# A change to a kernel

A Trainium2 kernel in raw Bass. Each change is traced through the code before it is run; then its result is given, and at the end why.

## The inputs

From the reference program:

~~~python
kernel_name = 'mk_perceiver_d1_seqx_r4_73dd31'
~~~

The reference program's inputs, by name, type and shape:

~~~text
x: float32 [1, 128, 512]
ctx_2048: float32 [1, 12544, 512]
mask_BxS2_ff1: float32 [1, 12544]
L0_xattn_Wq: float32 [512, 512]
L0_xattn_bq: float32 [512]
L0_xattn_Wk: float32 [512, 512]
L0_xattn_bk: float32 [512]
L0_xattn_Wv: float32 [512, 512]
L0_xattn_bv: float32 [512]
L0_xattn_Wqf: float32 [64, 32]
L0_xattn_Wkf: float32 [64, 32]
L0_xattn_Wo: float32 [512, 512]
L0_xattn_bo: float32 [512]
L0_attn_w_qkv: float32 [1536, 512]
L0_attn_w_swiglu: float32 [4096, 512]
L0_attn_w_out: float32 [512, 2048]
L0_ffn_w_router: float32 [2, 512]
L0_ffn_w_fc: float32 [2, 2048, 512]
L0_ffn_w_proj: float32 [2, 512, 2048]
~~~

## The kernel

This version passes the check below. Parts that the changes do not touch are left out, as marked.

~~~python
import concourse.bass as bass
from concourse import mybir
from contextlib import ExitStack
P = 128
D = 512
KC = D // P
NH = 16
HD = D // NH
FD = 64
NF = NH * FD
S_CTX = 12544
HALF = 256
CHUNK = 2 * HALF
TILES = CHUNK // P
NH_CTX = S_CTX // HALF
LAST = NH_CTX // 2
LAST_TILES = NH_CTX % 2 * (HALF // P)
NT = S_CTX // P
GRP = P // HD
GF = GRP * FD
NPAIR = NF // P
PAIR = 2 * HD
JOBS = 4
DFF = 2048
LN_EPS = 1e-5
RMS_EPS = 1.1920929e-07
DEN_EPS = 1e-8
CUM_EPS = 1e-6
SWI_HALF = KC * DFF
QKV_AT, SWI_AT = 0, KC * 3 * D
EARLY = SWI_AT + SWI_HALF
PIECE = 1024
NPIECE = EARLY // PIECE
STAGE = EARLY - 8 * PIECE
def perceiver_kernel(nc, x_in, ctx_in, mask_in, wq_in, bq_in, wk_in, bk_in, wv_in, bv_in, bdq_in, bdk_in,
                     bo_in, wo_in, early_in, swib_in, wout_in, wr_in, fc_in, proj_in, ident_in, tri_in, out):
    f32, f32r = mybir.dt.float32, mybir.dt.float32r
    ALU, ACT, AX = mybir.AluOpType, mybir.ActivationFunctionType, mybir.AxisListType
    ctx = ExitStack()
    with ctx:
        def sb(name, shape, dt=f32, where=ctx):
            return where.enter_context(nc.sbuf_tensor(name, shape, dt))
        def sem(name):
            return ctx.enter_context(nc.semaphore(name))
# ... lines 45 to 48 left out
        bias_cols = sb("bias_cols", [P, 2 * KC])
        qf_T = sb("qf_T", [P, NPAIR, P])
        ksum_acc = sb("ksum_acc", [P, NF])
        stat = sb("stat", [P, 32])
        moments = sb("moments", [P, 2, 6])
        half = sb("half", [P, 1])
        rms_eps = sb("rms_eps", [P, 1])
        ones = sb("ones", [P, PAIR])
        den = sb("den", [P, NH])
        rden = sb("rden", [P, NH])
# ... lines 59 to 68 left out
        bd = sb("bd", [P, 2, P], f32r, phase)
        keys_2 = sb("keys_2", [P, 2, NPAIR, CHUNK], f32r, phase)
        fb = sb("fb", [P, 2, 2, P], f32, phase)
        kf = sb("kf", [P, 2, NPAIR, P], f32, phase)
        kf_2 = sb("kf_2", [P, 2, NPAIR, 2, P], f32r, phase)
        v_2 = sb("v_2", [P, 2, NPAIR, 2, PAIR], f32r, phase)
        phase.close()
        kv_parts = sb("kv_parts", [P, NPAIR, 2, P])
        kv_k = sb("kv_k", [P, NPAIR, PAIR])
        ksum_k = sb("ksum_k", [P, NPAIR, PAIR])
        bv = sb("bv", [P, D])
        bo = sb("bo", [P, D])
        tri = sb("tri", [P, P])
        w_o = sb("w_o", [P, KC, D])
        w_out = sb("w_out", [P, DFF // P, D])
        fc0 = sb("fc0", [P, KC, DFF])
        swi_b = sb("swi_b", [P, SWI_HALF])
        att = sb("att", [P, D])
        act_T = sb("act_T", [P, KC, P])
        x1 = sb("x1", [P, D])
        eq = sb("eq", [P, D])
        gate = sb("gate", [P, 2, D])
        hid = sb("hid", [P, 2, D])
        z1 = hid[:, 0, :]
        hid_T = sb("hid_T", [P, KC, P])
        wexp = kv_parts[:, 0:2, :, :].rearrange("p j x f -> p (j x f)")
        wval = kv_parts[:, 2:4, :, :].rearrange("p j x f -> p (j x f)")
        rcum = kv_parts[:, 4:6, :, :].rearrange("p j x f -> p (j x f)")
        hid_T2 = [hid_T, kv_parts[:, 0:2, :, :].rearrange("p j x f -> p (j x) f")]
        w_qkv = early[:, QKV_AT:SWI_AT].rearrange("p (k n) -> p k n", k=KC)
        swi_a = early[:, SWI_AT:EARLY]
        w_swi = [x.rearrange("p (k n) -> p k n", k=KC) for x in (swi_a, swi_b[:, :])]
        proj0 = swi_a.rearrange("p (k n) -> p k n", n=D)
        fc1 = swi_b[:, :].rearrange("p (k n) -> p k n", k=KC)
        def staged(at, n):
            return early[:, STAGE + at:STAGE + at + n]
        wq = staged(0, KC * D).rearrange("p (k n) -> p k n", k=KC)
        wk_raw = staged(KC * D, KC * D).rearrange("p (m k n) -> p m k n", m=KC, k=KC)
        ctx_raw_b = early[:, 0:KC * HALF].rearrange("p (k t) -> p k t", k=KC)
        wv_raw = staged(2 * KC * D, KC * D).rearrange("p (k n) -> p k n", k=KC)
        z0 = staged(3 * KC * D, D)
        z0_T = staged(3 * KC * D + D, D).rearrange("p (k t) -> p k t", k=KC)
        q_T = staged(3 * KC * D + 2 * D, D).rearrange("p (k t) -> p k t", k=KC)
        bdq = staged(3 * KC * D + 3 * D, GF)
        bdk = staged(3 * KC * D + 3 * D + GF, P)
        def bank(name):
            return ctx.enter_context(nc.psum_tensor(name, [P, 512], f32))
        k_bank = bank("k_bank")
        v_bank = bank("v_bank")
        f_ps = [bank("f_ps0"), bank("f_ps1")]
        kv_ps = ctx.enter_context(nc.psum_tensor("kv_ps", [P, NPAIR, 2, P], f32))
        kv_bank = [kv_ps[:, 2 * b:2 * b + 2, :, :].rearrange("p a b c -> p (a b c)") for b in range(4)]
        k_first = [k_bank, v_bank, kv_bank[2], kv_bank[3]]
        k_ps, v_ps = [k_bank[:, :], v_bank[:, :]], [kv_bank[1], kv_bank[2]]
        turn_ps = [kv_bank[3], f_ps[1]]
        o_ps = [v_bank[:, 0:D // 2], kv_bank[1][:, 0:D // 2]]
        half_ps = [kv_bank[0][:, 0:D // 2], kv_bank[3][:, 0:D // 2]]
        num_ps, den_ps = kv_bank[0], v_bank
        x_loaded = sem("x_loaded")
        ident_loaded = sem("ident_loaded")
        wk_loaded = [sem(f"wk_loaded{i}") for i in range(3)]
        ctxa_loaded = [sem("ctxa_loaded0"), sem("ctxa_loaded1")]
        bdk_loaded = sem("bdk_loaded")
        bias_loaded = sem("bias_loaded")
        wq_loaded = sem("wq_loaded")
        wv_loaded = sem("wv_loaded")
        mask_loaded = sem("mask_loaded")
        ctx_loaded = sem("ctx_loaded")
        ctxb_loaded = sem("ctxb_loaded")
        early_loaded = sem("early_loaded")
        tail_small_loaded = sem("tail_small_loaded")
        swib_loaded = sem("swib_loaded")
        wout_loaded = sem("wout_loaded")
        wo_loaded = sem("wo_loaded")
        fc0_loaded = sem("fc0_loaded")
        proj0_loaded = sem("proj0_loaded")
        fc1_loaded = sem("fc1_loaded")
        proj1_loaded = sem("proj1_loaded")
        out_stored = sem("out_stored")
        consts_set = sem("consts_set")
        chain = sem("vector_chain")
        var_ready = sem("var_ready")
        rstd_ready = sem("rstd_ready")
        square_eps = sem("square_eps")
        rms_ready = sem("rms_ready")
        wk_hi_ready = sem("wk_hi_ready")
        wk_lo_ready = sem("wk_lo_ready")
        bd_hi_ready = sem("bd_hi_ready")
        bd_lo_ready = sem("bd_lo_ready")
        wv_hi_ready = sem("wv_hi_ready")
        wv_lo_ready = sem("wv_lo_ready")
        z0_ready = sem("z0_ready")
        z0T_done = sem("z0T_done")
        z0T_ready = sem("z0T_ready")
        q_done = sem("q_done")
        q_ready = sem("q_ready")
        qf_done = sem("qf_done")
        qf_ready = sem("qf_ready")
        ctx_hi_ready = sem("ctx_hi_ready")
        ctx_lo_ready = sem("ctx_lo_ready")
        ctx3_loaded = sem("ctx3_loaded")
        ctx0_hi_ready = sem("ctx0_hi_ready")
        ctx0_lo_ready = sem("ctx0_lo_ready")
        k_done = sem("k_done")
        k_hi_ready = sem("k_hi_ready")
        k_lo_ready = sem("k_lo_ready")
        v_done = sem("v_done")
        v_hi_ready = sem("v_hi_ready")
# ... lines 177 to 192 left out
        ksum_ready = sem("ksum_ready")
        den_done = sem("den_done")
        num_done = sem("num_done")
        act_ready = sem("act_ready")
        actT_done = sem("actT_done")
        actT_ready = sem("actT_ready")
        o_done = sem("o_done")
        qkv_done = sem("qkv_done")
        squares_ready = sem("squares_ready")
        gateq_ready = sem("gateq_ready")
        expk_ready = sem("expk_ready")
        wval_ready = sem("wval_ready")
        cum_done = sem("cum_done")
        g_done = sem("g_done")
        u_done = sem("u_done")
# ... lines 208 to 223 left out
        def _(sp):
            def load_wk(i):
                sp.dma_start(wk_raw[:, wk_parts[i], :, :], wk_in[:, wk_parts[i], :, :]).then_inc(wk_loaded[i], 16)
# ... lines 227 to 237 left out
            def load_half(h):
                sp.wait_ge(ctx_lo_ready, 2 * h - 4)
                sp.dma_start(ctx_raw[:, :, :], ctx_in[h, :, :, :]).then_inc(ctx_loaded, 16)
# ... lines 241 to 255 left out
            sp.dma_start(bo[:, :], bo_in).then_inc(tail_small_loaded, 16)
            sp.dma_start(tri[:, :], tri_in).then_inc(tail_small_loaded, 16)
            sp.dma_start(w_router[:, :, :], wr_in).then_inc(tail_small_loaded, 16)
            sp.wait_ge(kv_done, NT + 1)
# ... lines 260 to 270 left out
            for b in range(2):
                cols = slice(b * D // 2, (b + 1) * D // 2)
                sp.wait_ge(out_ready, b + 1)
                sp.dma_start(out[0, :, cols], hid[:, 0, cols]).then_inc(out_stored, 16)
            sp.wait_ge(out_stored, 32)
        @block.gpsimd
        def _(pool):
# ... lines 278 to 280 left out
            def rstd(n, col, m):
                pool.wait_ge(var_ready, n)
                pool.tensor_tensor(stat[:, col:col + m], stat[:, col:col + m],
                                   half[:, 0:1].to_broadcast([P, m]), ALU.pow).then_inc(rstd_ready, 1)
            def split_ctx_low(g, s, t, raw=ctx_raw):
                pool.wait_ge(ctx_hi_ready, g - TILES + 1)
                cols = slice(t * P, (t + 1) * P)
                pool.tensor_tensor(ctx_lo[:, s, :, cols], raw[:, :, t % 2 * P:(t % 2 + 1) * P],
                                   ctx_hi[:, s, :, cols].bitcast(f32), ALU.subtract).then_inc(ctx_lo_ready, 1)
            def add_features(n, t, first=False):
                pool.wait_ge(kf_ready, n + 1)
                pool.wait_ge(consts_set, 3) if first else pool.wait_ge(ksum_added, n)
                pool.tensor_tensor(ksum_acc[:, :].rearrange("p (j f) -> p j f", f=P),
                                   ksum_acc[:, :].rearrange("p (j f) -> p j f", f=P), kf[:, t % 2, :, :], ALU.add)\
                    .then_inc(ksum_added, 1)
            def period(c, s, splits=TILES):
                n = TILES * c
                for t in range(TILES):
                    if t < splits:
                        split_ctx_low(n + 2 * TILES + t, s, t)
                    add_features(n + t, t)
# ... lines 302 to 318 left out
            pool.memset(kv_k[:, :, :], 0.0).then_inc(kv_zero, 1)
            pool.memset(ksum_k[:, :, :], 0.0).then_inc(kv_zero, 1)
            pool.wait_ge(tail_small_loaded, 16 * 4)
            pool.wait_ge(den_left, 1)
            pool.tensor_tensor(att[:, :].rearrange("p (h e) -> p h e", h=NH),
                               bv[:, :].rearrange("p (h e) -> p h e", h=NH),
                               den[:, :].unsqueeze(2).to_broadcast([P, NH, HD]), ALU.mult).then_inc(bv_den_ready, 1)
            rstd(2, 8, 2)
            for i in range(2):
                pool.wait_ge(squares_ready, i + 1)
                pool.tensor_tensor(stat[:, 10 + i:11 + i], stat[:, 10 + i:11 + i], rms_eps[:, :], ALU.add)\
                    .then_inc(square_eps, 1)
                pool.wait_ge(square_eps, i + 1)
                pool.tensor_tensor(stat[:, 10 + i:11 + i], stat[:, 10 + i:11 + i], half[:, 0:1], ALU.pow)\
                    .then_inc(rms_ready, 1)
            rstd(3, 8, 1)
        @block.scalar
        def _(act):
            act.wait_ge(consts_set, 1)
            act.activation(stat[:, 31:32], half[:, :], ACT.Copy)
            act.dma_start(bias_cols[:, 0:KC], bq_in).then_inc(bias_loaded, 16)
            act.dma_start(bias_cols[:, KC:2 * KC], bk_in).then_inc(bias_loaded, 16)
# ... lines 341 to 343 left out
            def split_ctx_high(h, s, t):
                act.wait_ge(ctx_loaded, 16 * (h - 2))
                split_tile_high(s, t)
            def split_tile_high(s, t, raw=ctx_raw):
                act.activation(ctx_hi[:, s, :, t * P:(t + 1) * P], raw[:, :, t % 2 * P:(t % 2 + 1) * P], ACT.Copy)\
                   .then_inc(ctx_hi_ready, 1)
            def keys_high(c, s, m, src, n):
                act.wait_ge(k_done, KC * c + m + 1)
                for h in range(2):
                    rows = slice(PAIR * h, PAIR * (h + 1))
                    act.activation(keys_2[rows, s, 2 * m + h, 0:n], src[rows, 0:n], ACT.Identity,
                                   bias=bias_cols[rows, KC + m:KC + m + 1]).then_inc(k_hi_ready, 1)
            def values_high(n, t, first, bank=v_bank):
                act.wait_ge(v_done, n + 1)
                if not first:
                    act.wait_ge(kv_done, n - 1)
                act.activation(v_2[:, t % 2, :, 0, :], bank[:, :].rearrange("p (j e) -> p j e", e=PAIR),
                               ACT.Copy).then_inc(v_hi_ready, 1)
            def features_share(n, i, first):
                job = JOBS * n + i
                act.wait_ge(f_done, job + 1)
                if not (first and i < 2):
                    act.wait_ge(fsum_ready, job - 1)
                act.activation(fb[:, i % 2, :, :], f_ps[i % 2][:, :].rearrange("p (j x f) -> p j x f", j=2, x=2)
                               [:, :, 1, :], ACT.Copy).then_inc(fb_ready, 1)
            def features_high(n, t):
                act.wait_ge(kf_ready, n + 1)
                act.activation(kf_2[:, t % 2, :, 0, :], kf[:, t % 2, :, :], ACT.Copy).then_inc(kf_hi_ready, 1)
            def features_high_last(b):
                act.wait_ge(kf_ready, NT + b)
                js = slice(b * NPAIR // 2, (b + 1) * NPAIR // 2)
                act.activation(kf_2[:, 1, js, 0, :], kf[:, 1, js, :], ACT.Copy).then_inc(kf_hi_ready, 1)
            def tile(n, t, first=False, keys=(), splits=()):
                features_share(n, 0, first and t == 0)
                if not (first and t == 0):
                    features_high(n - 1, t - 1)
                features_share(n, 1, first and t == 0)
                values_high(n, t, first)
                for x in splits:
                    split_ctx_high(*x)
                features_share(n, 2, False)
                features_share(n, 3, False)
                for k in keys:
                    keys_high(*k)
            def tile_last(n, t):
                features_share(n, 0, False)
                features_high(n - 1, t - 1)
                for i in (1, 2):
                    features_share(n, i, False)
                values_high(n, t, False, k_bank if t else v_bank)
                features_share(n, 3, False)
            def period(c, s, splits=TILES, keys=CHUNK):
                n = TILES * c
                for t in range(TILES):
                    tile(n + t, t, keys=((c + 1, 1 - s, t, k_bank, keys),),
                         splits=((2 * c + 4 + t // 2, s, t),) if t < splits else ())
            def split_wk_high(i):
                act.wait_ge(wk_loaded[i], 16)
                act.activation(wk_hi[:, wk_parts[i], :, :], wk_raw[:, wk_parts[i], :, :], ACT.Copy).then_inc(wk_hi_ready, 1)
            def split_ctx0_high(i):
                raw, ks, at = ctx0_parts[i]
                act.activation(ctx_hi[:, 0, ks, at:at + HALF], raw[:, ks, :], ACT.Copy).then_inc(ctx0_hi_ready, 1)
# ... lines 406 to 443 left out
            for h in range(2):
                rows, cols = slice(FD * h, FD * (h + 1)), slice(HD * h, HD * (h + 1))
                last = act.activation(ksum_k[rows, :, cols],
                                      v_bank[rows, :].rearrange("p (j e) -> p j e", e=PAIR)[:, :, cols], ACT.Copy)
            last.then_inc(ksum_ready, 1)
            act.wait_ge(kv_done, NT)
            for b in range(2):
                act.activation(kv_parts[:, 2 * b:2 * b + 2, :, :], kv_ps[:, 2 * b:2 * b + 2, :, :], ACT.Copy)\
                   .then_inc(kv_left[0], 1)
            act.wait_ge(den_done, 1)
            act.activation(den[:, :], den_ps[:, :].rearrange("p (h e) -> p h e", h=NH)[:, :, 0], ACT.Copy)\
               .then_inc(den_left, 1)
            act.wait_ge(qkv_done, 1)
            act.activation(eq[:, :], k_ps[1], ACT.Square, scale=D ** -0.5, accum_out=stat[:, 10:11])\
               .then_inc(squares_ready, 1)
            act.wait_ge(rms_ready, 1)
            act.activation(wexp, k_ps[1], ACT.Exp, scale=stat[:, 10:11]).then_inc(expk_ready, 1)
            act.wait_ge(qkv_done, 2)
            act.wait_ge(squares_ready, 1)
            act.activation(eq[:, :], k_ps[0], ACT.Square, scale=D ** -0.5, accum_out=stat[:, 11:12])\
               .then_inc(squares_ready, 1)
            act.wait_ge(squares_ready, 2)
            act.wait_ge(rms_ready, 2)
            act.activation(eq[:, :], k_ps[0], ACT.Sigmoid, scale=stat[:, 11:12]).then_inc(gateq_ready, 1)
            for n in range(DFF // D):
                act.wait_ge(g_done, n + 1)
# ... lines 470 to 481 left out
        def _(pe):
            def three(out_ps, st_hi, st_lo, mv_hi, mv_lo, start, stop, **kw):
                pe.matmul(out_ps, st_lo, mv_hi, start=start, stop=False, **kw)
                pe.matmul(out_ps, st_hi, mv_lo, start=False, stop=False, **kw)
                return pe.matmul(out_ps, st_hi, mv_hi, start=False, stop=stop, **kw)
            def keys_0(m, b, first=False):
                cols = slice(b * HALF, (b + 1) * HALF)
                for k in range(KC):
                    if first and k % 2 == 0:
                        pe.wait_ge(ctx0_lo_ready, 2 * b + k // 2 + 1)
                    last = three(k_first[m][:, cols], wk_hi[:, m, k, :], wk_lo[:, m, k, :], ctx_hi[:, 0, k, cols],
                                 ctx_lo[:, 0, k, cols], k == 0, k == KC - 1)
                if b == 1:
                    last.then_inc(k_done, 1)
            def keys(c, s, m, jobs, n=CHUNK):
                pe.wait_ge(ctx_lo_ready, TILES * (c - 1) + n // P)
                pe.wait_ge(k_lo_ready, 2 * (KC * c + m))
                for k in range(KC):
                    last = three(k_bank[:, 0:n], wk_hi[:, m, k, :], wk_lo[:, m, k, :],
                                 ctx_hi[:, s, k, 0:n], ctx_lo[:, s, k, 0:n], k == 0, k == KC - 1)
                    if k == KC - 1:
                        last.then_inc(k_done, 1)
                    if k % 2 == 0:
                        feature_job(*jobs[k // 2])
            def value_step(n, s, t, k, bank=v_bank):
                last = three(bank[:, :], ctx_hi[:, s, k, t * P:(t + 1) * P], ctx_lo[:, s, k, t * P:(t + 1) * P],
                             wv_hi[:, k, :], wv_lo[:, k, :], k == 0, k == KC - 1)
                if k == KC - 1:
                    last.then_inc(v_done, 1)
            def values(n, s, t, jobs):
                pe.wait_ge(v_lo_ready, n)
                for k in range(KC):
                    value_step(n, s, t, k)
                    if k % 2 == 0:
                        feature_job(*jobs[k // 2])
            def values_last(n, s, t, jobs):
                pe.wait_ge(v_lo_ready, n - t)
                if t == 1:
                    pe.wait_ge(k_lo_ready, 2 * KC * (LAST + 1))
                for k in range(KC):
                    value_step(n, s, t, k, k_bank if t else v_bank)
                    feature_job(*jobs[k])
                    if t == 1 and k in (1, 2):
                        if k == 1:
                            pe.wait_ge(v_lo_ready, NT - 1)
                            pe.wait_ge(ksum_added, NT - LAST_TILES)
                        feature_sums(0, k - 1)
            def values_0(jobs):
# ... lines 530 to 535 left out
                pe.wait_ge(q_ready, 1)
                for j in range(NPAIR):
                    last = pe.matmul(kv_bank[j // 4][:, (j % 4) * P:(j % 4 + 1) * P], bdq[:, (j % 2) * P:(j % 2 + 1) * P],
                                     q_T[:, j // 2, :], start=True, stop=True)
                    if j % 4 == 3:
                        last.then_inc(qf_done, 1)
                feature_job(*jobs[1])
                value_step(0, 0, 0, 3)
            def feature_job(c, s, n, t, i, first=False):
                if t == 0:
                    pe.wait_ge(k_lo_ready, 2 * (KC * c + i + 1))
                if not (first and t == 0 and i < 2):
                    pe.wait_ge(fsum_ready, JOBS * n + i - 1)
                for j in (2 * i, 2 * i + 1):
                    last = pe.matmul(f_ps[i % 2][:, (j % 2) * 2 * P:(j % 2 + 1) * 2 * P],
                                     keys_2[:, s, j, t * P:(t + 1) * P], bd[:, :, :].rearrange("p x f -> p (x f)"),
                                     start=True, stop=True)
                last.then_inc(f_done, 1)
            def key_values(n, t, first=False):
                pe.wait_ge(v_lo_ready, n + 1)
                pe.wait_ge(kf_lo_ready, n + 1)
                for j in range(NPAIR):
                    last = key_value(j, t, first and j % 2 == 0, False)
                last.then_inc(kv_done, 1)
            def key_value(j, t, start, stop):
                return pe.matmul(kv_ps[:, j, :, :].rearrange("p x f -> p (x f)"),
                                 v_2[:, t % 2, j, :, :].rearrange("p x e -> p (x e)"),
                                 kf_2[:, t % 2, j, :, :].rearrange("p x f -> p (x f)"),
                                 start=start, stop=stop, skip_group_check=True)
            def feature_sums(part, b):
                for j in range(b * NPAIR // 2, (b + 1) * NPAIR // 2):
                    last = pe.matmul(v_bank[:, j * PAIR:(j + 1) * PAIR],
                                     kf[:, part - 1, j, :] if part else ksum_acc[:, j * P:(j + 1) * P], ones[:, :],
                                     start=part == 0 and j == 0, stop=part == LAST_TILES, skip_group_check=True)
                return last
            def period_0():
                for t in range(TILES):
                    jobs = [(0, 0, t, t, i, True) for i in range(JOBS)]
                    if t == 0:
                        values_0(jobs)
# ... lines 576 to 583 left out
            def period(c, s, n_keys=CHUNK):
                n = TILES * c
                for t in range(TILES):
                    jobs = [(c, s, n + t, t, i) for i in range(JOBS)]
                    values(n + t, s, t, jobs[0:2])
                    keys(c + 1, 1 - s, t, jobs[2:4], n_keys)
                    key_values(n + t - 1, t + 1)
            def period_last(c, s):
                n = TILES * c
                for t in range(LAST_TILES):
                    values_last(n + t, s, t, [(c, s, n + t, t, i) for i in range(JOBS)])
                    key_values(n + t - 1, t + 1)
                for b in range(2):
                    feature_sums(1, b)
                for b in range(2):
                    pe.wait_ge(kf_ready, NT + b)
                    last = feature_sums(2, b)
                last.then_inc(ksumT_done, 1)
                pe.wait_ge(v_lo_ready, NT)
                for b in range(2):
                    pe.wait_ge(kf_lo_ready, NT + b)
                    for j in range(b * NPAIR // 2, (b + 1) * NPAIR // 2):
                        last = key_value(j, 1, False, True)
                    last.then_inc(kv_done, 1)
            def keep_warm(n, by=None, of=None):
                for _ in range(n):
                    pe.matmul(k_bank[:, :], ident[:, :] if by is None else by, x_sb[:, :] if of is None else of,
                              start=True, stop=True)
            def transposes(ps, src):
                for k in range(KC):
                    last = pe.transpose(ps[:, k * P:(k + 1) * P], src[:, k * P:(k + 1) * P], ident[:, :])
                return last
            def rows(ps, act_t, w, at, start=True, stop=True, turned=0, n=D):
                for k in range(KC):
                    if turned and k % 2 == 0:
                        pe.wait_ge(actT_ready, 2 * turned - 1 + k // 2)
                    last = pe.matmul(ps, act_t[:, k, :], w[:, k, at:at + n], start=start and k == 0,
                                     stop=stop and k == KC - 1)
                return last
            pe.wait_ge(consts_set, 3)
            keep_warm(3, ksum_acc[:, 0:P], ksum_acc[:, 0:D])
            for m in range(KC):
                if m < 3:
                    pe.wait_ge(wk_lo_ready, m + 1)
                keys_0(m, 0, m == 0)
            for m in range(KC):
                keys_0(m, 1, m == 0)
                if m == 0:
                    pe.wait_ge(ident_loaded, 16)
                    pe.wait_ge(z0_ready, 2)
                    transposes(f_ps[0], z0).then_inc(z0T_done, 1)
            pe.wait_ge(z0T_ready, 1)
            pe.wait_ge(wq_loaded, 32)
            for m in range(KC):
                for k in range(KC):
                    last = pe.matmul(f_ps[1][:, m * P:(m + 1) * P], wq[:, k, m * P:(m + 1) * P],
                                     z0_T[:, k, :], start=k == 0, stop=k == KC - 1)
            last.then_inc(q_done, 1)
            pe.wait_ge(bd_lo_ready, 1)
            period_0()
            with pe.Fori(1, LAST - 3, 2) as c:
                period(c, 1)
                period(c + 1, 0)
            period(LAST - 3, 1)
            period(LAST - 2, 0)
            period(LAST - 1, 1, HALF)
            period_last(LAST, 0)
            pe.wait_ge(ksum_ready, 1)
            for j in range(NPAIR):
                last = pe.matmul(den_ps[:, j * PAIR:(j + 1) * PAIR], qf_T[:, j, :], ksum_k[:, j, :], start=True, stop=True)
            last.then_inc(den_done, 1)
            for part in range(2):
                for b in range(2):
                    pe.wait_ge(kv_left[b], part + 1)
                    for j in (4 * b + 2 * part, 4 * b + 2 * part + 1):
                        for x in range(2):
                            last = pe.matmul(f_ps[b][:, (j % 4) * P:(j % 4 + 1) * P], kv_parts[:, j, x, :], ident[:, :],
                                             is_transpose=True, start=x == 0, stop=x == 1, skip_group_check=True)
                    if part == 1:
                        last.then_inc(kvT_done, 1)
            for j in range(NPAIR):
                if j % 4 == 0:
                    pe.wait_ge(kv_k_ready[j // 4], 1)
                last = pe.matmul(num_ps[:, j * PAIR:(j + 1) * PAIR], qf_T[:, j, :], kv_k[:, j, :],
                                 start=True, stop=True)
            last.then_inc(num_done, 1)
            def turn(n, src, ps):
                for b in range(2):
                    pe.wait_ge(act_ready, 2 * n - 1 + b)
                    for k in (0, 1):
                        last = pe.transpose(ps[b][:, k * P:(k + 1) * P], src[:, (2 * b + k) * P:(2 * b + k + 1) * P],
                                            ident[:, :])
                    last.then_inc(actT_done, 1)
            keep_warm(2)
            turn(1, att, turn_ps)
            pe.wait_ge(wo_loaded, 16)
            for b in range(2):
                rows(o_ps[b], act_T, w_o, b * D // 2, turned=1, n=D // 2).then_inc(o_done, 1)
            keep_warm(1)
            turn(2, att, turn_ps)
            pe.wait_ge(early_loaded, 16 * NPIECE)
            rows(k_ps[1], act_T, w_qkv, D, turned=2).then_inc(qkv_done, 1)
            pe.wait_ge(tail_small_loaded, 16 * 4)
            for k in range(KC):
                last = pe.matmul(k_ps[0], act_T[:, k, :], w_qkv[:, k, 0:D], start=k == 0, stop=k == KC - 1)
                if k == 2:
                    pe.wait_ge(expk_ready, 1)
                    pe.matmul(f_ps[0][:, :], tri[:, :], wexp, start=True, stop=True).then_inc(cum_done, 1)
            last.then_inc(qkv_done, 1)
            rows(v_ps[0], act_T, w_qkv, 2 * D).then_inc(qkv_done, 1)
            pe.wait_ge(wval_ready, 1)
            pe.matmul(f_ps[1][:, :], tri[:, :], wval, start=True, stop=True).then_inc(cum_done, 1)
            turn(3, att, turn_ps)
            def hidden_turn(n):
                pe.wait_ge(hid_ready, n + 1)
                if n >= 2:
                    pe.wait_ge(hidT_ready, n - 1)
                transposes(f_ps[n % 2], hid[:, n % 2, :]).then_inc(hidT_done, 1)
            def hidden_down(n, w, at, first, last_one):
                pe.wait_ge(hidT_ready, n + 1)
                for b, k in ([(b, k) for b in range(2) for k in range(KC)] if last_one else
                             [(b, k) for k in range(KC) for b in range(2)]):
                    last = pe.matmul(half_ps[b], hid_T2[n % 2][:, k, :], w[:, at + k, b * D // 2:(b + 1) * D // 2],
                                     start=first and k == 0, stop=last_one and k == KC - 1)
                    if last_one and k == KC - 1:
                        last.then_inc(down_done, 1)
            nd = DFF // D
            for n in range(nd + 2):
                if n < nd:
                    if n >= 2:
                        pe.wait_ge(hid_ready, n - 1)
                    if n == 2:
                        pe.wait_ge(swib_loaded, 16)
                    rows(k_ps[n % 2], act_T, w_swi[n // 2], (n % 2) * 2 * D, turned=0 if n else 3).then_inc(g_done, 1)
                    rows(v_ps[n % 2], act_T, w_swi[n // 2], (n % 2) * 2 * D + D).then_inc(u_done, 1)
                if 1 <= n <= nd:
                    hidden_turn(n - 1)
                if n >= 2:
                    if n == 2:
                        pe.wait_ge(wout_loaded, 16)
                    hidden_down(n - 2, w_out, (n - 2) * KC, n == 2, n == nd + 1)
            keep_warm(1)
            turn(4, att, turn_ps)
            pe.wait_ge(actT_ready, 8)
            for k in range(KC):
                last = pe.matmul(v_ps[0][:, 0:2], act_T[:, k, :], w_router[:, k, :], start=k == 0,
                                 stop=k == KC - 1)
            last.then_inc(logit_done, 1)
            pe.wait_ge(fc0_loaded, 16)
            for n in range(2 * nd + 2):
                if n < 2 * nd:
                    if n == nd:
                        pe.wait_ge(fc1_loaded, 16)
                    if n >= 2:
                        pe.wait_ge(hid_ready, nd + n - 1)
                    rows(k_ps[n % 2], act_T, fc0 if n < nd else fc1, (n % nd) * D).then_inc(fc_done, 1)
                if 1 <= n <= 2 * nd:
                    hidden_turn(nd + n - 1)
                if n >= 2:
                    m = n - 2
                    if m == 0:
                        pe.wait_ge(proj0_loaded, 16)
# ... lines 746 to 749 left out
        def _(dve):
            links = [0]
            def link(ins):
                links[0] += 1
                ins.then_inc(chain, 1)
                dve.wait_ge(chain, links[0])
            halves = [slice(0, D // 2), slice(D // 2, D)]
            def moments_of(src):
                link(dve.bn_stats(stat[:, 0:6], src))
                link(dve.bn_aggr(stat[:, 6:8], stat[:, 0:6]))
                dve.tensor_scalar(stat[:, 8:9], stat[:, 7:8], LN_EPS, None, ALU.add).then_inc(var_ready, 1)
            def normed(n, dst, src, ready):
                dve.wait_ge(rstd_ready, n)
                for cols in halves:
                    dve.tensor_scalar(dst[:, cols], src[:, cols], stat[:, 6:7], stat[:, 8:9],
                                      ALU.subtract, ALU.mult).then_inc(ready, 1)
            def keys_low(c, s, m, src, n):
                for h in range(2):
                    dve.wait_ge(k_hi_ready, 2 * (KC * c + m) + h + 1)
                    rows, other = slice(PAIR * h, PAIR * (h + 1)), slice(PAIR * (1 - h), PAIR * (2 - h))
                    dve.scalar_tensor_tensor(
                        out=keys_2[other, s, 2 * m + h, 0:n], in0=src[rows, 0:n],
                        scalar=bias_cols[rows, KC + m:KC + m + 1],
                        in1=keys_2[rows, s, 2 * m + h, 0:n].bitcast(f32), op0=ALU.add, op1=ALU.subtract)\
                       .then_inc(k_lo_ready, 1)
            def values_low(n, t, bank=v_bank):
                dve.wait_ge(v_hi_ready, n + 1)
                dve.tensor_tensor(v_2[:, t % 2, :, 1, :], bank[:, :].rearrange("p (j e) -> p j e", e=PAIR),
                                  v_2[:, t % 2, :, 0, :].bitcast(f32), ALU.subtract).then_inc(v_lo_ready, 1)
            def features_sum(n, t, i, first):
                if i == 0 and not first:
                    dve.wait_ge(ksum_added, n - 1)
                    dve.wait_ge(kf_lo_ready, n - 1)
                dve.wait_ge(fb_ready, JOBS * n + i + 1)
                dve.tensor_tensor(kf[:, t % 2, 2 * i:2 * i + 2, :],
                                  f_ps[i % 2][:, :].rearrange("p (j x f) -> p j x f", j=2, x=2)[:, :, 0, :],
                                  fb[:, i % 2, :, :], ALU.add).then_inc(fsum_ready, 1)
            def masked_features(n, t):
                dve.wait_ge(fsum_ready, JOBS * n + JOBS)
                dve.tensor_scalar(kf[:, t % 2, :, :], kf[:, t % 2, :, :], 0.0, mask[:, bass.ds(n, 1)], ALU.max,
                                  ALU.mult)\
                   .then_inc(kf_ready, 1)
            def features_low(n, t):
                dve.wait_ge(kf_hi_ready, n + 1)
                dve.tensor_tensor(kf_2[:, t % 2, :, 1, :], kf[:, t % 2, :, :], kf_2[:, t % 2, :, 0, :].bitcast(f32),
                                  ALU.subtract)\
                   .then_inc(kf_lo_ready, 1)
            def features_low_last(b):
                js = slice(b * NPAIR // 2, (b + 1) * NPAIR // 2)
                dve.wait_ge(kf_hi_ready, NT + b)
                dve.tensor_tensor(kf_2[:, 1, js, 1, :], kf[:, 1, js, :], kf_2[:, 1, js, 0, :].bitcast(f32),
                                  ALU.subtract).then_inc(kf_lo_ready, 1)
            def masked_features_last(b):
                js = slice(b * NPAIR // 2, (b + 1) * NPAIR // 2)
                dve.tensor_scalar(kf[:, 1, js, :], kf[:, 1, js, :], 0.0, mask[:, NT - 1:NT], ALU.max, ALU.mult)\
                   .then_inc(kf_ready, 1)
            def tile(n, t, first=False, keys=()):
# ... lines 807 to 818 left out
            def tile_last(n, t):
                features_sum(n, t, 0, False)
                features_low(n - 1, t - 1)
                for i in (1, 2):
                    features_sum(n, t, i, False)
                values_low(n, t, k_bank if t else v_bank)
                features_sum(n, t, 3, False)
                if t < LAST_TILES - 1:
                    masked_features(n, t)
            def period(c, s, keys=CHUNK):
                n = TILES * c
                for t in range(TILES):
                    tile(n + t, t, keys=((c + 1, 1 - s, t, k_bank, keys),))
            def queries_out():
                for b in range(2):
                    dve.wait_ge(qf_done, b + 1)
                    dve.tensor_scalar(qf_T[:, 4 * b:4 * b + 4, :], kv_bank[b].rearrange("p (k t) -> p k t", k=4),
                                      0.0, None, ALU.max).then_inc(qf_ready, 1)
            def wk_low(i):
                dve.wait_ge(wk_hi_ready, i + 1)
                dve.tensor_tensor(wk_lo[:, wk_parts[i], :, :], wk_raw[:, wk_parts[i], :, :],
                                  wk_hi[:, wk_parts[i], :, :].bitcast(f32), ALU.subtract).then_inc(wk_lo_ready, 1)
            def ctx0_low(i):
                raw, ks, at = ctx0_parts[i]
                dve.wait_ge(ctx0_hi_ready, i + 1)
                dve.tensor_tensor(ctx_lo[:, 0, ks, at:at + HALF], raw[:, ks, :],
                                  ctx_hi[:, 0, ks, at:at + HALF].bitcast(f32), ALU.subtract).then_inc(ctx0_lo_ready, 1)
# ... lines 846 to 860 left out
            dve.wait_ge(z0T_done, 1)
            dve.tensor_copy(z0_T, f_ps[0][:, :].rearrange("p (k t) -> p k t", k=KC)).then_inc(z0T_ready, 1)
            dve.wait_ge(wv_hi_ready, 1)
            dve.tensor_tensor(wv_lo[:, 0:KC // 2, :], wv_raw[:, 0:KC // 2, :],
# ... lines 865 to 868 left out
            for m in range(KC):
                last = dve.tensor_scalar(q_T[:, m, :], f_ps[1][:, m * P:(m + 1) * P], bias_cols[:, m:m + 1],
                                         None, ALU.add)
            last.then_inc(q_ready, 1)
# ... lines 873 to 892 left out
                   .then_inc(kv_left[1], 1)
            dve.wait_ge(kv_zero, 2)
            for b in range(2):
                dve.wait_ge(kvT_done, b + 1)
                parts = f_ps[b][:, :].rearrange("p (j x e) -> p j e x", j=4, x=2)
                for h in range(2):
                    rows, cols = slice(FD * h, FD * (h + 1)), slice(HD * h, HD * (h + 1))
                    last = dve.tensor_reduce(kv_k[rows, 4 * b:4 * b + 4, cols], parts[rows, :, cols, :], AX.X, ALU.add)
                last.then_inc(kv_k_ready[b], 1)
            dve.wait_ge(den_left, 1)
            link(dve.tensor_scalar(rden[:, :], den[:, :], DEN_EPS, None, ALU.add))
            link(dve.reciprocal(rden[:, :], rden[:, :]))
            def by_head(a):
                return a.rearrange("p (h e) -> p h e", h=NH)
            def per_head(a):
                return a.unsqueeze(2).to_broadcast([P, NH, HD])
            dve.wait_ge(bv_den_ready, 1)
            dve.wait_ge(num_done, 1)
            link(dve.tensor_tensor(att[:, :], num_ps, att[:, :], ALU.add))
            for b in range(2):
                a = by_head(att[:, :])[:, b * NH // 2:(b + 1) * NH // 2, :]
                dve.tensor_tensor(a, a, per_head(rden[:, :])[:, b * NH // 2:(b + 1) * NH // 2, :], ALU.mult)\
                   .then_inc(act_ready, 1)
            def turned(n):
                for b in range(2):
                    dve.wait_ge(actT_done, 2 * n - 1 + b)
                    dve.tensor_copy(act_T[:, 2 * b:2 * b + 2, :],
                                    turn_ps[b][:, 0:2 * P].rearrange("p (k t) -> p k t", k=2))\
                       .then_inc(actT_ready, 1)
            turned(1)
            link(dve.tensor_tensor(x1[:, :], x_sb[:, :], bo[:, :], ALU.add))
            def centered(done, n, ps):
                for b, cols in enumerate(halves):
                    dve.wait_ge(done, n + b)
                    link(dve.tensor_tensor(x1[:, cols], x1[:, cols], ps[b], ALU.add))
                    link(dve.bn_stats(moments[:, b, :], x1[:, cols]))
                link(dve.bn_aggr(stat[:, 6:8], moments[:, :, :].rearrange("p b s -> p (b s)")))
                for cols in halves:
                    dve.tensor_scalar(att[:, cols], x1[:, cols], stat[:, 6:7], None, ALU.subtract).then_inc(act_ready, 1)
            centered(o_done, 1, o_ps)
            dve.tensor_scalar(stat[:, 8:9], stat[:, 7:8], LN_EPS, None, ALU.add)
            link(dve.tensor_scalar(stat[:, 9:10], stat[:, 7:8], 1.0 + RMS_EPS, RMS_EPS * LN_EPS, ALU.mult, ALU.add))
            dve.tensor_scalar(rms_eps[:, :], stat[:, 9:10], RMS_EPS, None, ALU.mult).then_inc(var_ready, 1)
            turned(2)
            dve.wait_ge(rstd_ready, 2)
            link(dve.tensor_scalar(z1, x1[:, :], stat[:, 6:7], stat[:, 8:9], ALU.subtract, ALU.mult))
            link(dve.tensor_tensor(x1[:, :], x1[:, :], z1, ALU.add))
            dve.wait_ge(cum_done, 1)
            link(dve.tensor_scalar(rcum, f_ps[0][:, :], CUM_EPS, None, ALU.add))
            link(dve.reciprocal(rcum, rcum))
            dve.wait_ge(qkv_done, 3)
            dve.scalar_tensor_tensor(out=wval, in0=v_ps[0], scalar=stat[:, 9:10], in1=wexp, op0=ALU.mult, op1=ALU.mult)\
               .then_inc(wval_ready, 1)
            dve.wait_ge(gateq_ready, 1)
            link(dve.tensor_tensor(rcum, rcum, eq[:, :], ALU.mult))
            dve.wait_ge(cum_done, 2)
            for cols in halves:
                dve.tensor_tensor(att[:, cols], f_ps[1][:, cols], rcum[:, cols], ALU.mult).then_inc(act_ready, 1)
            turned(3)
            def hidden_turned(n):
                dve.wait_ge(hidT_done, n + 1)
                dve.tensor_copy(hid_T2[n % 2][:, :, :], f_ps[n % 2][:, :].rearrange("p (k t) -> p k t", k=KC))\
                   .then_inc(hidT_ready, 1)
            nd = DFF // D
            for n in range(nd):
                dve.wait_ge(gateg_ready, n + 1)
                e = gate[:, n % 2, :]
                link(dve.tensor_tensor(e, k_ps[n % 2], e, ALU.mult))
                dve.wait_ge(u_done, n + 1)
                dve.tensor_tensor(hid[:, n % 2, :], v_ps[n % 2], e, ALU.mult).then_inc(hid_ready, 1)
                hidden_turned(n)
            centered(down_done, 1, half_ps)
            dve.tensor_scalar(stat[:, 8:9], stat[:, 7:8], LN_EPS, None, ALU.add).then_inc(var_ready, 1)
            turned(4)
            dve.wait_ge(logit_done, 1)
            dve.wait_ge(rstd_ready, 3)
            dve.tensor_tensor(stat[:, 13:14], stat[:, 8:9], stat[:, 8:9], ALU.mult)
            link(dve.tensor_scalar(logit[:, 0:2], v_ps[0][:, 0:2], stat[:, 8:9], None, ALU.mult))
            link(dve.tensor_reduce(logit[:, 2:3], logit[:, 0:2], AX.X, ALU.max))
            dve.tensor_scalar(logit[:, 2:3], logit[:, 2:3], -1.0, None, ALU.mult).then_inc(logit_neg_ready, 1)
            dve.wait_ge(expl_ready, 1)
            link(dve.tensor_reduce(logit[:, 5:6], logit[:, 3:5], AX.X, ALU.add))
            link(dve.reciprocal(logit[:, 5:6], logit[:, 5:6]))
            link(dve.tensor_scalar(logit[:, 3:5], logit[:, 3:5], logit[:, 5:6], stat[:, 13:14], ALU.mult, ALU.mult))
            link(dve.tensor_tensor(logit[:, 6:7], logit[:, 3:4], logit[:, 4:5], ALU.is_ge))
            link(dve.tensor_scalar(logit[:, 7:8], logit[:, 6:7], -1.0, 1.0, ALU.mult, ALU.add))
            link(dve.tensor_tensor(logit[:, 6:8], logit[:, 6:8], logit[:, 3:5], ALU.mult))
            for n in range(2 * nd):
                e = n // nd
                dve.wait_ge(fc_half_ready, n + 1)
                h = gate[:, n % 2, :]
                link(dve.tensor_tensor(h, k_ps[n % 2], h, ALU.max))
                dve.scalar_tensor_tensor(out=hid[:, n % 2, :], in0=h, scalar=logit[:, 6 + e:7 + e], in1=h,
                                         op0=ALU.mult, op1=ALU.mult).then_inc(hid_ready, 1)
                hidden_turned(nd + n)
            for b, cols in enumerate(halves):
                dve.wait_ge(down_done, 3 + b)
                dve.tensor_tensor(hid[:, 0, cols], x1[:, cols], half_ps[b], ALU.add).then_inc(out_ready, 1)
def kernel(**inputs):
    import numpy as np
    import concourse.bacc as bacc
    from concourse.bass_utils import run_bass_kernel_spmd
    a = {k: np.asarray(v) for k, v in inputs.items()}
    def by_in(w):
        n_out, n_in = w.shape
        return w.T.reshape(n_in // P, P, n_out).transpose(1, 0, 2)
    def blocks(w, heads):
        b = np.zeros((HD * heads, FD * heads), w.dtype)
        for h in range(heads):
            b[HD * h:HD * (h + 1), FD * h:FD * (h + 1)] = w.T
        return b
    w_u, w_g = np.split(a["L0_attn_w_swiglu"], 2)
    swi = [by_in(np.concatenate([w[n * D:(n + 1) * D] for n in (2 * i, 2 * i + 1) for w in (w_g, w_u)])).reshape(P, -1)
           for i in range(2)]
    early = np.concatenate([by_in(a["L0_attn_w_qkv"]).reshape(P, -1), swi[0]], axis=1)
    arrays = {
# ... lines 1009 to 1018 left out
        "bdk": np.tile(blocks(a["L0_xattn_Wkf"], 2), (2, 1)),
# ... lines 1020 to 1027 left out
        "ident": np.eye(P, dtype=np.float32),
        "tri": np.triu(np.ones((P, P), np.float32)),
    }
    arrays = {f"in_{k}": np.ascontiguousarray(v) for k, v in arrays.items()}
    nc = bacc.Bacc("TRN2", target_bir_lowering=False, num_devices=1)
    args = [nc.dram_tensor(k, v.shape, mybir.dt.from_np(v.dtype), kind="ExternalInput").ap()
            for k, v in arrays.items()]
    args.append(nc.dram_tensor("out_0", (1, P, D), mybir.dt.float32, kind="ExternalOutput").ap())
    perceiver_kernel(nc, *args)
    r = run_bass_kernel_spmd(nc, [arrays], core_ids=[0])
    return r.results[0]["out_0"]
~~~

## The check

Each version is built for the chip and then run in the instruction-level simulator with its race detector on. The run must end, and the outputs must be finite and agree with the reference within bounds. A version can fail by a data race, a semaphore race, a deadlock, NaN or inf, wrong values, a read of memory that it has not written, or a refusal by the build. The simulator fills memory that was never written with NaN and refuses most reads of bytes that still belong to an earlier tile. The race detector takes semaphore waits and drains, with what follows from them, as order. Queue order serves between TensorE's matmuls and transposes, except in the row-tile case below; on another engine it does not order a compute instruction's write after an earlier compute instruction's read, whatever the distance. It also counts as data races, when nothing orders them, two engines on one PSUM bank and 32-partition quadrant, reads included; two matmuls from different row tiles of one tiling mode into one bank and quadrant; and two Pool instructions in which different Q7 cores both read or both write the same 16 partitions, the cores being counted from each operand's start partition. A wait on an engine's compute instruction covers its earlier compute instructions. Most reads of SBUF or PSUM bytes last written under another tensor's name are refused, padding included.

## Change 1, to the kernel above

~~~diff
--- before.py
+++ after.py
@@ -648,10 +648,13 @@
             period(LAST - 2, 0)
             period(LAST - 1, 1, HALF)
             period_last(LAST, 0)
+            def denominators(js):
+                for j in js:
+                    last = pe.matmul(den_ps[:, j * PAIR:(j + 1) * PAIR], qf_T[:, j, :], ksum_k[:, j, :], start=True,
+                                     stop=True)
+                return last
             pe.wait_ge(ksum_ready, 1)
-            for j in range(NPAIR):
-                last = pe.matmul(den_ps[:, j * PAIR:(j + 1) * PAIR], qf_T[:, j, :], ksum_k[:, j, :], start=True, stop=True)
-            last.then_inc(den_done, 1)
+            denominators(range(3))
             for part in range(2):
                 for b in range(2):
                     pe.wait_ge(kv_left[b], part + 1)
@@ -661,6 +664,7 @@
                                              is_transpose=True, start=x == 0, stop=x == 1, skip_group_check=True)
                     if part == 1:
                         last.then_inc(kvT_done, 1)
+            denominators(range(3, NPAIR)).then_inc(den_done, 1)
             for j in range(NPAIR):
                 if j % 4 == 0:
                     pe.wait_ge(kv_k_ready[j // 4], 1)
@@ -674,7 +678,7 @@
                         last = pe.transpose(ps[b][:, k * P:(k + 1) * P], src[:, (2 * b + k) * P:(2 * b + k + 1) * P],
                                             ident[:, :])
                     last.then_inc(actT_done, 1)
-            keep_warm(2)
+            keep_warm(1)
             turn(1, att, turn_ps)
             pe.wait_ge(wo_loaded, 16)
             for b in range(2):
@@ -690,9 +694,13 @@
                     pe.wait_ge(expk_ready, 1)
                     pe.matmul(f_ps[0][:, :], tri[:, :], wexp, start=True, stop=True).then_inc(cum_done, 1)
             last.then_inc(qkv_done, 1)
-            rows(v_ps[0], act_T, w_qkv, 2 * D).then_inc(qkv_done, 1)
-            pe.wait_ge(wval_ready, 1)
-            pe.matmul(f_ps[1][:, :], tri[:, :], wval, start=True, stop=True).then_inc(cum_done, 1)
+            for b in range(2):
+                rows(v_ps[0][:, b * D // 2:(b + 1) * D // 2], act_T, w_qkv, 2 * D + b * D // 2, n=D // 2)\
+                    .then_inc(qkv_done, 1)
+            for b in range(2):
+                pe.wait_ge(wval_ready, b + 1)
+                pe.matmul(f_ps[1][:, b * D // 2:(b + 1) * D // 2], tri[:, :], wval[:, b * D // 2:(b + 1) * D // 2],
+                          start=True, stop=True).then_inc(cum_done, 1)
             turn(3, att, turn_ps)
             def hidden_turn(n):
                 pe.wait_ge(hid_ready, n + 1)
@@ -940,13 +948,15 @@
             dve.wait_ge(cum_done, 1)
             link(dve.tensor_scalar(rcum, f_ps[0][:, :], CUM_EPS, None, ALU.add))
             link(dve.reciprocal(rcum, rcum))
-            dve.wait_ge(qkv_done, 3)
-            dve.scalar_tensor_tensor(out=wval, in0=v_ps[0], scalar=stat[:, 9:10], in1=wexp, op0=ALU.mult, op1=ALU.mult)\
-               .then_inc(wval_ready, 1)
+            for b, cols in enumerate(halves):
+                dve.wait_ge(qkv_done, 3 + b)
+                dve.scalar_tensor_tensor(out=wval[:, cols], in0=v_ps[0][:, cols], scalar=stat[:, 9:10], in1=wexp[:, cols],
+                                         op0=ALU.mult, op1=ALU.mult).then_inc(wval_ready, 1)
             dve.wait_ge(gateq_ready, 1)
-            link(dve.tensor_tensor(rcum, rcum, eq[:, :], ALU.mult))
-            dve.wait_ge(cum_done, 2)
             for cols in halves:
+                link(dve.tensor_tensor(rcum[:, cols], rcum[:, cols], eq[:, cols], ALU.mult))
+            for b, cols in enumerate(halves):
+                dve.wait_ge(cum_done, 2 + b)
                 dve.tensor_tensor(att[:, cols], f_ps[1][:, cols], rcum[:, cols], ALU.mult).then_inc(act_ready, 1)
             turned(3)
             def hidden_turned(n):
~~~

### Trace

**1. Hunks in order.**
- PE, denominators: the eight `den_ps` matmuls (`den_ps` is `v_bank`) become j = 0..2 before the `kv_parts` transposes and j = 3..7 after them. `den_done` stays on the last one.
- PE, `keep_warm(2)` becomes `keep_warm(1)`, writing `k_bank`.
- PE, qkv value rows: one 512-column group into `v_ps[0]` becomes two 256-column groups, each incrementing `qkv_done`. The `tri` by `wval` matmul into `f_ps[1]` becomes two halves, each behind `wval_ready` b + 1 and each incrementing `cum_done`.
- DVE: `wval` is made in two halves behind `qkv_done` 3 and 4. The `rcum` by `eq` product is halved. The `att` products wait on `cum_done` 2 and 3.

**2. Denominators: values and bits.** Is any column of `den_ps` missed or written twice? `range(3)` gives j = 0, 1, 2, columns 0 to 191. `range(3, NPAIR)` with NPAIR = 512 * 2 / 128 = 8 gives j = 3..7, columns 192 to 511. Each matmul is a complete group, `start=True, stop=True`, on its own 64 columns. A later start clears the bank's written bits and not its data, as the Trainium skill's PSUM page has it, and no later matmul accumulates onto the earlier columns. All eight results survive.

**3. Denominators: cycle and bank.** Can the later `den_done` starve the transposes? They wait on `kv_left[b]` at part + 1. ACT issues both `kv_left[0]` copies before `act.wait_ge(den_done, 1)`. The DVE lines that increment `kv_left[1]` are partly left out, but `.then_inc(kv_left[1], 1)` is printed ahead of `dve.wait_ge(den_left, 1)`. DVE's `kv_k` reductions need `kvT_done`, which PE gives before the second batch, so there is no cycle. On `v_bank`, ACT's read into `ksum_k` precedes `ksum_ready`, which PE waits for first. The next ACT read of the bank is behind `den_done`, on the last matmul. PE's matmuls finish in program order, so that one increment covers all eight.

**4. `keep_warm(1)`.** One `k_bank` write fewer. Its result is read by nobody: the qkv group later overwrites `k_ps[0]`, which is `k_bank`, with `start=k == 0`. It carries no semaphore. Closed.

**5. Which bank is `v_ps[0]`?** `k_ps, v_ps = [k_bank[:, :], v_bank[:, :]], [kv_bank[1], kv_bank[2]]` makes `v_ps[0]` equal to `kv_bank[1]`. `kv_bank[1]` is `kv_ps[:, 2:4, :, :]`, 2 * 2 * 128 = 512 fp32 = 2 KiB on every partition: one whole bank, not two. The two new halves are columns 0 to 255 and 256 to 511 of that bank, over all four quadrants.

**6. Counts of the new semaphore values.** `qkv_done`: 1 after the `k_ps[1]` rows, 2 after the `k_ps[0]` group, 3 after value half 0, 4 after value half 1. DVE waits 3 and 4, ACT waits 1 and 2. `wval_ready` goes 1, 2 against waits 1, 2. `cum_done` goes 1 (on `f_ps[0]`), 2, 3 against waits 1, 2, 3. One engine makes each increment, and each wait names a single value. The counts agree and no wait starves.

**7. Value halves against DVE's reading.** Does anything keep PE off `kv_bank[1]` while DVE reads its first half?

PE, b = 0: four matmuls into columns 0 to 255, the last with `.then_inc(qkv_done, 1)`, giving 3.

PE, b = 1: four matmuls into columns 256 to 511, issued directly behind. `rows` is called with `turned=0`, so its `pe.wait_ge(actT_ready, ...)` is skipped. There is no wait between the two calls.

DVE, b = 0: `dve.wait_ge(qkv_done, 3 + b)` passes at 3, and `scalar_tensor_tensor` reads `in0=v_ps[0][:, cols]` with columns 0 to 255. Half 1 of the group is complete only at 4, so this read is ordered after half 0's matmuls and not after half 1's.

In the other direction, PE first waits on DVE's result at `pe.wait_ge(wval_ready, b + 1)`, which stands after both `rows` calls. So the half 1 writes are not held behind the read either.

The columns are disjoint, but the unit is the bank and the quadrant. The Trainium skill's PSUM page reports that a TensorE write and a VectorE read in one bank and quadrant collide even at disjoint columns, and raise an error instead of stalling. Partitions 0 to 127 are used by both accesses, so all four quadrants meet. The check counts this pair as a data race.

**8. Could an indirect order rescue it?** Before this read DVE waits on `cum_done` 1, given by the `f_ps[0]` matmul ahead of both halves. It bounds nothing later. DVE's two links on `rcum` take time, so in one schedule PE may already have finished half 1, but time without a wait is not order. Between the `k_ps[0]` group and `wval_ready`, PE has no wait at all. The accesses stay unordered, whichever lands first.

**9. `f_ps[1]`, the cumulative halves.** The same question for the second pair. PE, b = 0 writes columns 0 to 255 and gives `cum_done` 2. PE, b = 1 waits `wval_ready` 2 and writes columns 256 to 511 of the same bank. DVE makes both `wval` halves, then the two `rcum` products, then `dve.wait_ge(cum_done, 2 + b)` with b = 0 and reads `f_ps[1][:, 0:256]`. `cum_done` 2 does not cover the b = 1 matmul, and PE's wait of 2 is met before the read. DVE read against PE write in one bank, unordered: a second fault of the same kind. The following `turn(3)` is behind `act_ready`, 5 for `kv_bank[3]` and 6 for `f_ps[1]`, and the sixth increment comes from the b = 1 product, so the transposes themselves are ordered.

**10. Remaining DVE operands.** `wval` and `wexp` are 512-column views of `kv_parts`, so `[:, cols]` is in range. `wexp` is written by ACT, and PE's `expk_ready` wait followed by `cum_done` 1 carries that order to DVE. `eq` is behind `gateq_ready`. Each `rcum` product is linked before the `att` product that uses it. One PSUM input per instruction: `v_ps[0]` or `f_ps[1]`. The operands are legal.

By contrast, other places that hand halves to DVE place them in separate banks: `o_ps` uses `v_bank` and `kv_bank[1]`, and `half_ps` uses `kv_bank[0]` and `kv_bank[3]`. The new halves share one.

**11. Weighing.** The denominators, the warm-up and the counts close. Two unordered PE-write against DVE-read pairs remain, on `kv_bank[1]` and then on `f_ps[1]`. The `kv_bank[1]` pair is met first. Neither changes a finite value by ordinary data flow, nor stops progress. The forecast is a data race, reported at the half 1 value matmuls against DVE's half 0 read.

Verdict before the run: it fails with a data race (chance of passing: 4 in 100).

### Result

The version failed with a data race.

~~~text
PsumBankConflict: PSUM bank conflict (core 0): DVE READ(kv_ps) and the earlier PE WRITE(kv_ps) both use PSUM bank 5, partitions 0-31, and nothing orders them: the earlier instruction is PE instruction #4114 and engine DVE is only synchronized with PE instructions through #4110.
Prior Instruction I-2798 :  PE Matmult out=[dt.float32@kv_ps_set+768:[[2048, 128], [1, 256]]] in=[dt.float32@early_set+5888:[[14336, 128], [1, 256]], dt.float32@act_T_set+384:[[512, 128], [1, 128]]] start_tensor_calc=False stop_tensor_calc=True tile_size=(128, 128) tile_position=(0, 0)  update:S[qkv_done]++1
Current Instruction I-3895 : DVE TensorScalarPtr wait:S[qkv_done]>=3 out=[dt.float32@kv_parts_set+512:[[2048, 128], [1, 256]]] in=[dt.float32@kv_ps_set+512:[[2048, 128], [1, 256]], dt.float32@stat_set+9:[[32, 128], [1, 1]], dt.float32@kv_parts_set:[[2048, 128], [1, 256]]] op0=AluOpType.mult reverse0=False op1=AluOpType.mult reverse1=False apply_transpose=False is_tensor_scalar_addr=False is_scalar_tensor_tensor=True is_tensor_tensor_scan=False negate_second_output=False  update:S[wval_ready]++1
~~~

## Trying a fix

Step 7 found this: PE #4114 is half 1's last matmul, `kv_ps` columns 768 to 1023; DVE's `qkv_done` wait at 3 covers only #4110 while it reads from 512, both in bank 5. Step 9 adds `f_ps[1]`. Each pair needs two idle banks; `kv_bank[2]` and `kv_bank[0]` are.

~~~diff
--- before.py
+++ after.py
@@ -124,4 +124,5 @@
         o_ps = [v_bank[:, 0:D // 2], kv_bank[1][:, 0:D // 2]]
         half_ps = [kv_bank[0][:, 0:D // 2], kv_bank[3][:, 0:D // 2]]
+        cum_ps = [f_ps[1][:, 0:D // 2], kv_bank[0][:, 0:D // 2]]
         num_ps, den_ps = kv_bank[0], v_bank
         x_loaded = sem("x_loaded")
@@ -696,9 +697,9 @@
             last.then_inc(qkv_done, 1)
             for b in range(2):
-                rows(v_ps[0][:, b * D // 2:(b + 1) * D // 2], act_T, w_qkv, 2 * D + b * D // 2, n=D // 2)\
+                rows(v_ps[b][:, 0:D // 2], act_T, w_qkv, 2 * D + b * D // 2, n=D // 2)\
                     .then_inc(qkv_done, 1)
             for b in range(2):
                 pe.wait_ge(wval_ready, b + 1)
-                pe.matmul(f_ps[1][:, b * D // 2:(b + 1) * D // 2], tri[:, :], wval[:, b * D // 2:(b + 1) * D // 2],
+                pe.matmul(cum_ps[b], tri[:, :], wval[:, b * D // 2:(b + 1) * D // 2],
                           start=True, stop=True).then_inc(cum_done, 1)
             turn(3, att, turn_ps)
@@ -951,5 +952,5 @@
             for b, cols in enumerate(halves):
                 dve.wait_ge(qkv_done, 3 + b)
-                dve.scalar_tensor_tensor(out=wval[:, cols], in0=v_ps[0][:, cols], scalar=stat[:, 9:10], in1=wexp[:, cols],
+                dve.scalar_tensor_tensor(out=wval[:, cols], in0=v_ps[b][:, 0:D // 2], scalar=stat[:, 9:10], in1=wexp[:, cols],
                                          op0=ALU.mult, op1=ALU.mult).then_inc(wval_ready, 1)
             dve.wait_ge(gateq_ready, 1)
@@ -958,5 +959,5 @@
             for b, cols in enumerate(halves):
                 dve.wait_ge(cum_done, 2 + b)
-                dve.tensor_tensor(att[:, cols], f_ps[1][:, cols], rcum[:, cols], ALU.mult).then_inc(act_ready, 1)
+                dve.tensor_tensor(att[:, cols], cum_ps[b], rcum[:, cols], ALU.mult).then_inc(act_ready, 1)
             turned(3)
             def hidden_turned(n):
~~~

Half 1 of the values moves to `kv_bank[2]`, half 1 of the sums to `kv_bank[0]`, so each DVE read and the next PE write use different banks. Earlier reads of both banks are behind `kv_left` and `act_ready`; later writes follow `wval_ready` 2 and `act_ready` 6. `turn(3)` needs `kv_bank[3]` and `f_ps[1]` first, and both are free then. All counts stay. The remaining risk is a hidden order in the left-out lines. Chance of passing: 90 in 100.

The patched version passed the check.

The pass confirms both bank splits together; it proves neither hunk alone, and the patched version was not run on a chip. The patch cures the fault and adds no wait, so the halves can still overlap. It gives up only spare room in `kv_bank[2]` and `kv_bank[0]`. "Each pair needs two idle banks" is false: each keeps its own and needs one more, and a wait would also have ordered the accesses.

## Why change 1 failed

The check's rule decides the case: two engines on one PSUM bank and quadrant race even at different columns, unless a semaphore wait or a drain, with what follows from it, orders them. In the passing kernel one 512-column group ended in a single `qkv_done` increment, and DVE waited for that. One `cum_done` increment protected the sums likewise.

A run on a chip would be harmed whenever the accesses overlap: the Trainium skill's PSUM page measures a TensorE write against a VectorE read, disjoint columns included, as `PSUM_COLLISION` with mostly wrong data read. Actual overlap here was not run.

The trace in hindsight. The forecast was right, and step 7 decided it, with step 5 showing that both halves lie in one bank.

Step 9's second pair, on `f_ps[1]`, holds by the code, but the failing run stopped earlier and never reported it. The patched version splits that pair too, so its pass does not show what the second fault alone would have done. Step 3 leaned partly on left-out lines for `kv_left[1]`. The patched version keeps the split denominators and the single `keep_warm`, so its pass settles those doubts for the simulator only.

To carry over. When one matmul group is split so that another engine can start on the first part, check that the parts lie in different PSUM banks or quadrants, or that the read of the first part and the writes of the later part are ordered, whichever comes first. Disjoint columns of one bank and quadrant do not separate the engines.
